# A change to a kernel

A Trainium2 kernel in raw Bass. Each change is traced through the code before it is run; then its result is given, and at the end why.

## The inputs

From the reference program:

~~~python
kernel_name = 'mk_flamingo_gated_d2_seqx_r8_d5ea69'
~~~

The reference program's inputs, by name, type and shape:

~~~text
x: float32 [64, 64, 128]
ctx_1024: float32 [64, 64, 128]
g_xattn: float32 [2]
g_ffn: float32 [2]
L0_xattn_wq_w: float32 [128, 1024]
L0_xattn_wq_b: float32 [1024]
L0_xattn_wk_w: float32 [128, 1024]
L0_xattn_wk_b: float32 [1024]
L0_xattn_wv_w: float32 [128, 1024]
L0_xattn_wv_b: float32 [1024]
L0_xattn_mk: float32 [1, 128, 1024]
L0_xattn_mv: float32 [1, 128, 1024]
L0_xattn_wo_w: float32 [1024, 128]
L0_xattn_wo_b: float32 [128]
L0_ffn_Wqkv: float32 [6, 128, 3072]
L0_ffn_q_scale: float32 [6, 64]
L0_ffn_k_scale: float32 [6, 64]
L0_ffn_Wo: float32 [6, 1024, 128]
L0_ffn_ln_g: float32 [6, 128]
L0_ffn_ln_b: float32 [6, 128]
L0_ffn_W1: float32 [6, 128, 682]
L0_ffn_b1: float32 [6, 682]
L0_ffn_W2: float32 [6, 341, 128]
L0_ffn_b2: float32 [6, 128]
L1_xattn_w_kv: float32 [128, 256]
L1_xattn_w_q: float32 [128, 128]
L1_xattn_w_la: float32 [128, 16]
L1_xattn_w_proj: float32 [128, 128]
L1_xattn_b_proj: float32 [128]
L1_xattn_att_weight: float32 [1]
L1_ffn_gate_w: float32 [8, 128]
L1_ffn_gate_bias: float32 [8]
L1_ffn_w1: float32 [8, 128, 128]
L1_ffn_w3: float32 [8, 128, 128]
L1_ffn_w2: float32 [8, 128, 128]
L1_ffn_sw1: float32 [256, 128]
L1_ffn_sw3: float32 [256, 128]
L1_ffn_sw2: float32 [128, 256]
~~~

## The kernel

This version passes the check below. Parts that the changes do not touch are left out, as marked.

~~~python
from contextlib import ExitStack
import concourse.bass as bass
from concourse import mybir
P = 128
B, S, D = 64, 64, 128
BT = P // S
NT = B // BT
H, DK = 16, 64
HP = H // 2
INNER = H * DK
MEM = 128
DEPTH = 6
# ... lines 13 to 41 left out
def build(nc, x, ctx, g_xattn, g_ffn, wq_w, wq_b, wk_w, wk_b, wv_w, wv_b, mk, mv, wo_w, wo_b,
# ... lines 43 to 45 left out
    with ExitStack() as stack:
        def sb(name, shape, dt=F32):
            return stack.enter_context(nc.sbuf_tensor(name, shape, dt))
        sems = {}
        def sem(name):
            if name not in sems:
                sems[name] = stack.enter_context(nc.semaphore(name))
            return sems[name]
# ... lines 54 to 60 left out
        ident = const("ident")
# ... lines 62 to 77 left out
        mkT = sb("mkT", [P, HP, MEM])
        mvn = sb("mvn", [P, INNER])
        qb = sb("qb", [P, HP])
        kb = sb("kb", [P, HP])
        vb = sb("vb", [P, 4, 2 * DK])
# ... lines 83 to 117 left out
        pj = [stack.enter_context(nc.psum_tensor(f"pj{i}", [P, 512], F32)) for i in range(2)]
        pt_ = stack.enter_context(nc.psum_tensor("turn", [P, 512], F32))
        sc = stack.enter_context(nc.psum_tensor("sc", [P, 1024], F32))
        pp = stack.enter_context(nc.psum_tensor("pp", [P, 512], F32))
# ... lines 122 to 125 left out
        qn = sb("qn", [P, 4, 512])
        U = [[bq[:, 1024 + 512 * i:1536 + 512 * i] for i in range(4)], [qn[:, i, :] for i in range(4)]]
# ... lines 128 to 132 left out
        fxn = sb("fxn", [P, FT * D])
        hT = sb("hT", [P, 2, 3, FT * P])
        ssc = sb("ssc", [P, 32])
        xh = sb("xh", [P, 32])
        ny = sb("ny", [P, 2, 32])
        nw = sb("nw", [P, 32])
        xsx = sb("xsx", [P, 2, 2, D])
        xcx = sb("xcx", [P, 2, 2, P])
        x_q = [bq[:, 1024 * i:1024 * i + 1024].rearrange("p (h t) -> p h t", h=HP) for i in range(2)]
# ... lines 142 to 151 stand in the diff
        def bc(ap, n):
            return ap.unsqueeze(len(ap.shape)).broadcast_to(list(ap.shape) + [n])
        def pbc(ap, n=P):
            return ap.partition_broadcast(n)
        s_ld = sem("loaded")
        loads = [0]
        ATT_LOADS = 4 * 16
        FFN_LOADS = (1 + 1 + 1 + 1 + 2 + 3 * 2) * 16
        wst1, wst3, wst2 = (w[:, :].rearrange("p (e d) -> p e d", e=NE) for w in (xq, xk, xv))
        sst = wqkv[:, 0:6 * P].rearrange("p (k e d) -> p k e d", k=3, e=2)
        eT = {1: mkn[:, :].rearrange("p (e d) -> p e d", e=NE), 3: mvn[:, :].rearrange("p (e d) -> p e d", e=NE),
              2: mkT[:, :, :]}
# ... lines 164 to 218 left out
        def past(eng, name, count):
            eng.wait_ge(sem(name), count + START)
        @block.sync
        def _(sp):
# ... lines 223 to 274 left out
            def shifted(dst, src, name):
                sp.dma_start(dst[:, :, 0:64], src[:, :, 0:64]).then_inc(sem(name), 16)
                for bb in range(BT):
                    r = bb * S
                    sp.dma_start(dst[r + 1:r + S, :, 64:D], src[r:r + S - 1, :, 64:D]).then_inc(sem(name), 16)
# ... lines 280 to 295 left out
            def x_tile(t, par):
                past(sp, "x_T", t - 1)
                past_waits(sp, "went_on")
                sp.dma_start(xsx[:, par, 0:1, :], Y[:, bass.ds(t, 1), :]).then_inc(sem("x_in%d" % par), 16)
                sp.dma_start(xsx[:, par, 1:2, :], CT[:, bass.ds(t, 1), :]).then_inc(sem("x_in%d" % par), 16)
# ... lines 301 to 328 left out
        def _(pool):
            def rsqrt_many(n):
                pool.wait_ge(sem("n_var"), n)
                nc.gpsimd.tensor_scalar(var[:, :], var[:, :], EPS, None, ALU.add).then_inc(sem("n_eps"), 1)
                pool.wait_ge(sem("n_eps"), n)
                nc.gpsimd.tensor_tensor(rstd[:, :], var[:, :], nhalf, ALU.pow).then_inc(sem("n_rstd"), 1)
            head_start(pool, "x_p", "d_un", "d_pr", "d_add", "d_nt", "f_eps", "f_rstd")
            nc.gpsimd.memset(xsd[:, :, :], 0.0)
            nc.gpsimd.memset(xsf[:, :, :, :], 0.0).then_inc(sem("edge"), 1)
            pool.wait_ge(sem("edge"), 1)
            nc.gpsimd.memset(hT[64:96, :, 2, :], 1.0).then_inc(sem("hT_one"), 1)
            pool.wait_ge(sem("hT_one"), 1)
            pool.wait_ge(s_ld, NLOAD)
            rsqrt_many(1)
# ... lines 343 to 357 stand in the diff
            def d_body(n, a, b, c):
                def unit(i):
                    if b:
                        if i == 0:
                            past(pool, "d_nt", b.g * 4 + 4)
                        uv = U[b.par][i].rearrange("p (h d) -> p h d", d=DK)
                        nc.gpsimd.tensor_tensor(uv, uv, bc(ny[:, b.par, 8 * i:8 * i + 8], DK), ALU.mult).then_inc(sem("d_un"), 1)
                def probs(p):
                    if c:
                        past(pool, "d_rc", c.g * 2 + (p + 1))
                        ev = e[:, p, :].rearrange("p (a t) -> p a t", t=S)
                        nc.gpsimd.tensor_tensor(ev, ev, bc(rc[:, p, 0:8], S), ALU.mult).then_inc(sem("d_pr"), 1)
                def turn_sum(i):
                    if a:
                        past(pool, "d_r", a.g * 4 + (i + 1))
                        nc.gpsimd.tensor_tensor(U[a.par][i], U[a.par][i], t2b[i % 2], ALU.add).then_inc(sem("d_add"), 1)
# ... lines 374 to 381 left out
                if a:
# ... lines 383 to 389 left out
                    nc.gpsimd.tensor_scalar(w, w, -0.5, 1.5, ALU.mult, ALU.add).then_inc(sem("d_nt"), 1)
# ... lines 391 to 393 left out
            def f_body(a, b, c, d):
                if a:
                    past(pool, "f_mv", a.g + 1)
                    nc.gpsimd.tensor_tensor(m2[:, 0:FT], var[:, 0:FT], const("eps")[:, 0:FT], ALU.add).then_inc(sem("f_eps"), 1)
# ... lines 398 to 405 left out
            def l_body(n, a, b, c, d):
                def second(g, h):
# ... lines 408 to 410 left out
                    nc.gpsimd.tensor_tensor(l_zb[h], l_e1[h], bc(h8(rc, 1, h), S), ALU.mult).then_inc(sem("l_z"), 1)
                def first(g, h):
                    nc.gpsimd.tensor_tensor(l_mb[h], l_e1[h], bc(h8(sm, 1, h), S), ALU.mult).then_inc(sem("l_m1"), 1)
                def mixture(g, h):
# ... lines 415 to 418 left out
                    nc.gpsimd.tensor_tensor(l_pb[h], l_mb[h], l_zb[h], ALU.add).then_inc(sem("l_p"), 1)
# ... lines 420 to 450 left out
        def _(act):
            head_start(act, "x_xc", "x_e", "x_c0", "x_oc", "d_xc", "d_sq", "d_ln", "d_rn", "d_vc", "d_tc", "d_e", "d_pc", "d_oc", "f_gl", "f_xT")
            act.wait_ge(s_ld, NLOAD)
            nc.scalar.activation(tg[:, :], gates[:, :], ACT.Tanh).then_inc(sem("tanh"), 1)
            for r in (slice(0, 64), slice(64, P)):
                for a2 in range(2):
                    nc.scalar.copy(foldb[r, a2 * 64:a2 * 64 + 64], ident[r, r])
            nc.scalar.copy(bandb[:, :, :], const("band").unsqueeze(1).broadcast_to([P, HP, S])).then_inc(sem("cast"), 1)
            for i in range(2):
# ... lines 460 to 499 stand in the diff
                    if a:
                        past(act, "d_ch", a.g * 4 + (i + 1))
                        past(act, "d_ss", a.g * 4 + (i - 1))
                        nc.scalar.activation(sqb[i % 2], pj[i % 2][:, :], ACT.Square).then_inc(sem("d_sq"), 1)
                def turned(i):
                    if b:
                        past(act, "d_tt", b.g * 4 + (i + 1))
                        if i == 0:
                            past(act, "d_s", b.g)
                        dst = (qT if i < 2 else kT)[:, (i % 2) * 4:(i % 2) * 4 + 4, :]
                        nc.scalar.copy(dst.rearrange("p h t -> p (h t)"), pt_[:, :]).then_inc(sem("d_tc"), 1)
                def probsT(p):
                    if c:
# ... lines 513 to 515 left out
                        nc.scalar.copy(pT[:, p, :], pp[:, :]).then_inc(sem("d_pc"), 1)
                def outT(a2):
                    if c:
# ... lines 519 to 522 left out
                        nc.scalar.copy(ov, po[a2][:, :].rearrange("p (q t) -> p q t", t=P)).then_inc(sem("d_oc"), 1)
                def values(bb):
                    if a:
# ... lines 526 to 528 left out
                        nc.scalar.copy(Vd[a.par][:, bb, :], pj[bb][:, :]).then_inc(sem("d_vc"), 1)
                def exps(p):
                    if b:
                        past(act, "d_sub", b.g * 2 + (p + 1))
                        nc.scalar.activation(e[:, p, :], e[:, p, :], ACT.Exp).then_inc(sem("d_e"), 1)
# ... lines 534 to 537 left out
                if n:
                    past(act, "d_xT", n.g + 1)
                    past(act, "d_vp", n.g * 2 - 2)
                    nc.scalar.copy(xcT[:, n.par, :], pt_[:, 0:P]).then_inc(sem("d_xc"), 1)
# ... lines 542 to 552 left out
                if a:
                    past(act, "d_ln", a.g + 1)
                    past(act, "d_un", a.g * 4 - 4)
                    nc.scalar.activation(ny[:, a.par, :], xh[:, :], ACT.Exp, scale=-0.5).then_inc(sem("d_rn"), 1)
# ... lines 557 to 560 left out
            def f_body(a, b, c, d):
                def gelu(j):
                    if c:
# ... lines 564 to 566 left out
                        nc.scalar.activation(e[0:n, j % 2, 0:256], pj[j % 2][0:n, 0:256], ACT.Gelu, bias=fb1[0:n, 1, j:j + 1]).then_inc(sem("f_gl"), 1)
                gelu(0)
                gelu(1)
                if b:
                    past(act, "f_xnT", b.g + 1)
                    past(act, "f_h", b.g * 3 - 3)
                    nc.scalar.activation(kT[:, 2 * b.par:2 * b.par + 2, :].rearrange("p a t -> p (a t)"), pp[:, 0:2 * P], ACT.Identity, scale=fg[:, 0:1], bias=fg[:, 1:2]).then_inc(sem("f_xT"), 1)
# ... lines 574 to 583 left out
            def l_body(n, a, b, c, d):
                def exp1(g, h):
                    act.wait_ge(sem("l_sub"), g * 2 + (h + 1))
                    nc.scalar.activation(l_e1[h], l_e1[h], ACT.Exp, scale=L1D ** -0.5).then_inc(sem("l_e"), 1)
                def exp2(g, h):
                    act.wait_ge(sem("l_sub2"), g * 2 + (h + 1))
                    nc.scalar.activation(l_zb[h], l_zb[h], ACT.Exp).then_inc(sem("l_e2"), 1)
                def turned(g, h):
                    u = g * 2 + h
                    act.wait_ge(sem("l_pt"), u + 1)
                    reaches(act, "l_pv", u - 1)
                    nc.scalar.copy(pT[:, h, :], pp[:, :]).then_inc(sem("l_ptc"), 1)
                if a:
# ... lines 597 to 599 left out
                    nc.scalar.copy(xcT[:, :, :].rearrange("p a t -> p (a t)"), pt_[:, 0:2 * P]).then_inc(sem("l_xcT"), 1)
                if d:
# ... lines 602 to 604 left out
                    nc.scalar.copy(oT[:, 0, :], po[0][:, 128:256]).then_inc(sem("l_oTc"), 1)
# ... lines 606 to 619 left out
                if a:
# ... lines 621 to 623 left out
                    nc.scalar.copy(CT[:, t, :], pt_[:, 3 * P:4 * P]).then_inc(sem("l_V"), 1)
                if n:
# ... lines 626 to 629 left out
                    nc.scalar.copy(xs[:, 1, :], CT[:, t, :]).then_inc(sem("l_in"), 1)
# ... lines 631 to 636 left out
                if a:
# ... lines 638 to 640 left out
                    nc.scalar.copy(GR[:, t, :], pt_[:, 2 * P:2 * P + L1H]).then_inc(sem("l_grc"), 1)
                if c:
# ... lines 643 to 645 left out
                    nc.scalar.copy(tmp[:, :], po[0][:, 0:P]).then_inc(sem("l_o"), 1)
# ... lines 647 to 655 left out
            nc.scalar.copy(egT[:, :], pp[:, 0:NE]).then_inc(sem("g_c"), 1)
            def r_body(a, b):
                if a:
# ... lines 659 to 661 left out
                    nc.scalar.copy(xcT[:, 0, :], pt_[:, 0:P]).then_inc(sem("r_xT"), 1)
                    act.wait_ge(sem("r_xT"), g + 1)
                    past_waits(act, "went_on")
                    nc.scalar.copy(CT[:, t, :], xcT[:, 0, :]).then_inc(sem("r_XT"), 1)
                if b:
                    g, _ = b
                    act.wait_ge(sem("r_mx"), g + 1)
                    nc.scalar.activation(ss[:, 0, :], ss[:, 1, :], ACT.Exp, bias=mx[:, 0, 0:1], accum_out=sm[:, 0, 0:1]).then_inc(sem("r_e"), 1)
# ... lines 670 to 676 left out
        def _(dve):
            def normalise(n, combine):
                with dve.Fori(0, NT // NB) as t:
                    if combine:
                        some = bass.ds(t * NB, NB)
                        nc.vector.scalar_tensor_tensor(X[:, some, :], Y[:, some, :], tg[:, 1:2], X[:, some, :], ALU.mult, ALU.add).then_inc(sem("n_x"), 1)
# ... lines 683 to 688 left out
                nc.vector.tensor_tensor(m2[:, :], st[:, :, 2], st[:, :, 5], ALU.add).then_inc(sem("n_1"), 1)
# ... lines 690 to 693 left out
                nc.vector.scalar_tensor_tensor(var[:, :], m2[:, :], 1.0 / D, dif[:, :], ALU.mult, ALU.add).then_inc(sem("n_var"), 1)
# ... lines 695 to 701 left out
            head_start(dve, "x_ev", "x_m", "x_r", "x_c1", "x_res", "d_r", "d_ss", "d_cl", "d_mx", "d_sub", "d_sm", "d_rc", "d_res",
                       "f_xn", "f_hT", "f_st", "f_ag", "f_mv")
            dve.wait_ge(s_ld, NLOAD)
            nc.vector.tensor_scalar(law[:, 1:2], law[:, 0:1], -1.0, 1.0, ALU.mult, ALU.add)
            dve.wait_ge(sem("tanh"), 1)
            nc.vector.tensor_scalar(xq[:, :], xq[:, :], DK ** -0.5, None, ALU.mult)
            nc.vector.tensor_scalar(qb[:, :], qb[:, :], DK ** -0.5, None, ALU.mult)
            normalise(1, False)
            def x_body(n, a, b, c):
                def plus_bias(what, i):
                    if a:
                        past(dve, "x_ch", a.g * 6 + (4 + i if what == "v" else 2 * i + "qk".index(what)) + 1)
                        hs = slice(4 * i, 4 * i + 4)
                        if what == "q":
                            if i == 0:
# ... lines 717 to 775 stand in the diff
            normalise(2, False)
            def d_body(n, a, b, c):
                def rope(i):
                    if a:
                        w = i // 2
                        past(dve, "d_sq", a.g * 4 + (i + 1))
                        past(dve, "d_tt", a.g * 4 + (i - 7))
                        past(dve, "d_add", a.g * 4 + (i - 1))
                        pv = pj[i % 2][:, :].rearrange("p (h d) -> p h d", d=DK)
                        t1v = U[a.par][i].rearrange("p (h d) -> p h d", d=DK)
                        t2v = t2b[i % 2].rearrange("p (h a d) -> p h a d", a=2, d=DK // 2)
                        swapped = pj[i % 2][:, :].rearrange("p (h a d) -> p h a d", a=2, d=DK // 2)[:, :, ::-1, :]
                        cos = rc_[:, w, :].unsqueeze(1).broadcast_to([P, 8, DK])
                        sin = rs_[:, w, :].rearrange("p (a d) -> p a d", a=2).unsqueeze(1).broadcast_to([P, 8, 2, DK // 2])
                        nc.vector.tensor_tensor(t1v, pv, cos, ALU.mult)
                        nc.vector.tensor_tensor(t2v, swapped, sin, ALU.mult).then_inc(sem("d_r"), 1)
                def square_sum(i):
                    if a:
                        past(dve, "d_sq", a.g * 4 + (i + 1))
                        nc.vector.tensor_reduce(ss[:, i, :], sqb[i % 2].rearrange("p (h d) -> p h d", d=DK), AX, ALU.add).then_inc(sem("d_ss"), 1)
# ... lines 796 to 800 left out
                def row_max(p):
                    if b:
                        past(dve, "d_s", b.g + 1)
                        sv = sc[:, p * 512:p * 512 + 512].rearrange("p (a t) -> p a t", t=S)
                        nc.vector.tensor_reduce(mx[:, p, 0:8], sv, AX, ALU.max).then_inc(sem("d_mx"), 1)
                def below_max(p):
                    if b:
                        past(dve, "d_mx", b.g * 2 + (p + 1))
                        past(dve, "d_pt", b.g * 2 + (p - 1))
                        sv = sc[:, p * 512:p * 512 + 512].rearrange("p (a t) -> p a t", t=S)
                        nc.vector.tensor_tensor(e[:, p, :].rearrange("p (a t) -> p a t", t=S), sv, bc(mx[:, p, 0:8], S), ALU.subtract).then_inc(sem("d_sub"), 1)
                def row_sum(p):
                    if b:
                        past(dve, "d_e", b.g * 2 + (p + 1))
                        nc.vector.tensor_reduce(sm[:, p, 0:8], e[:, p, :].rearrange("p (a t) -> p a t", t=S), AX, ALU.add).then_inc(sem("d_sm"), 1)
                def invert(p):
                    if b:
                        past(dve, "d_sm", b.g * 2 + (p + 1))
                        past(dve, "d_pr", b.g * 2 + (p - 1))
                        nc.vector.reciprocal(rc[:, p, 0:8], sm[:, p, 0:8]).then_inc(sem("d_rc"), 1)
# ... lines 821 to 837 left out
                if c:
                    past(dve, "d_wo", c.g + 1)
                    nc.vector.tensor_tensor(Y[:, c.t, :], pp[:, 0:D], Y[:, c.t, :], ALU.add).then_inc(sem("d_res"), 1)
            def f_body(a, b, c, d):
# ... lines 842 to 847 left out
                def gated(j):
                    if c:
# ... lines 850 to 853 left out
                        nc.vector.scalar_tensor_tensor(hT[0:n, c.par, j, :], pj[j % 2][0:n, 256:512], fb1[0:n, 0, j:j + 1], e[0:n, j % 2, 0:256], ALU.add, ALU.mult).then_inc(sem("f_hT"), 1)
# ... lines 855 to 868 left out
                if d:
                    past(dve, "f_y", d.g + 1)
                    ds = bass.ds(d.t * FT, FT)
                    nc.vector.tensor_tensor(Y[:, ds, :], sc[:, d.par * 512:d.par * 512 + 2 * D].rearrange("p (a d) -> p a d", a=2), Y[:, ds, :], ALU.add).then_inc(sem("y_ready"), FT)
# ... lines 873 to 892 left out
            def l_body(n, a, b, c, d):
                def max1(g, h):
# ... lines 895 to 900 left out
                    nc.vector.tensor_tensor(l_e1[h], scv, bc(h8(mx, 0, h), S), ALU.subtract).then_inc(sem("l_sub"), 1)
                def sum1(g, t, h):
                    u = g * 2 + h
                    dve.wait_ge(sem("l_e"), u + 1)
                    nc.vector.tensor_reduce(h8(sm, 0, h), l_e1[h], AX, ALU.add).then_inc(sem("l_sum"), 1)
# ... lines 906 to 911 left out
                def max2(g, h):
# ... lines 913 to 916 left out
                    nc.vector.tensor_tensor(l_zb[h], l_zb[h], bc(h8(mx, 1, h), S), ALU.subtract).then_inc(sem("l_sub2"), 1)
                def sum2(g, h):
# ... lines 919 to 921 left out
                    nc.vector.tensor_reduce(s2, l_zb[h], AX, ALU.add).then_inc(sem("l_sum2"), 1)
# ... lines 923 to 925 left out
                    nc.vector.scalar_tensor_tensor(l_zb[h], l_zb[h], law[:, 0:1], bc(r2, S), ALU.mult, ALU.mult).then_inc(sem("l_m2"), 1)
# ... lines 927 to 930 left out
                if a:
# ... lines 932 to 934 left out
                    nc.vector.tensor_copy(kT[:, 0, :], pj[0][:, P:2 * P]).then_inc(sem("l_kT"), 1)
                    reaches(dve, "l_s", g * 2)
                    nc.vector.tensor_copy(kT[:, 1, :], pj[0][:, 0:P]).then_inc(sem("l_qT"), 1)
                if d:
                    g, t = d
                    dve.wait_ge(sem("l_pr"), g + 1)
                    nc.vector.tensor_tensor(oT[:, 1, :], po[1][:, P:2 * P], lpb[:, :], ALU.add).then_inc(sem("l_tmp"), 1)
                if b:
                    sum1(*b, 0)
                if d:
                    g, t = d
                    dve.wait_ge(sem("l_tmp"), g + 1)
                    nc.vector.scalar_tensor_tensor(X[:, t, :], oT[:, 1, :], tg[:, 2:3], X[:, t, :], ALU.mult, ALU.add).then_inc(sem("l_res"), 1)
                if c:
                    sum2(c[0], 1)
                if a:
                    gv = pj[1][0:L1H, 0:P].rearrange("p (b t) -> p b t", b=BT)
                    nc.vector.tensor_reduce(l_gm[:, 0:2], gv, AX, ALU.max)
                    nc.vector.tensor_reduce(l_gm[:, 2:4], gv, AX, ALU.add).then_inc(sem("l_gm"), 1)
                if b:
                    max1(b[0], 1)
                if a:
                    g, _ = a
                    dve.wait_ge(sem("l_gm"), g + 1)
                    nc.vector.tensor_scalar(l_gm[:, 2:4], l_gm[:, 2:4], 0.5 / S, None, ALU.mult).then_inc(sem("l_g1"), 1)
                if a:
                    g, _ = a
                    dve.wait_ge(sem("l_g1"), g + 1)
                    nc.vector.scalar_tensor_tensor(l_gm[:, 4:6], l_gm[:, 0:2], 0.5, l_gm[:, 2:4], ALU.mult, ALU.add).then_inc(sem("l_g2"), 1)
                if a:
# ... lines 965 to 967 left out
                    nc.vector.tensor_copy(l_gb.rearrange("p (b s) -> p b s", b=BT), bc(l_gm[:, 4:6], S)).then_inc(sem("l_gb"), 1)
# ... lines 969 to 977 left out
            def r_body(a, b):
                if b:
# ... lines 980 to 988 left out
                    nc.vector.scalar_tensor_tensor(ss[:, 3, :], ss[:, 0, :], rc[:, 0, 0:1], egb[:, :], ALU.mult, ALU.add).then_inc(sem("r_sb"), 1)
# ... lines 990 to 1002 left out
                    nc.vector.tensor_tensor(G[:, t, :], rn[:, 1, :], rn[:, 2, :], ALU.add).then_inc(sem("r_g"), 1)
            pipeline(dve, NT, r_body)
            acc = oT[:, 0:MT, :]
            with dve.Fori(0, NM) as m:
# ... lines 1007 to 1011 left out
                for ex in range(NEX):
# ... lines 1013 to 1017 left out
                    if ex == 0:
                        nc.vector.tensor_tensor(acc, yv, bc(gt, D), ALU.mult).then_inc(sem("m_acc"), 1)
                        continue
                    av = qn[:, ex % 2, :].rearrange("p (a d) -> p a d", a=MT)
                    if ex < NE:
                        nc.vector.tensor_tensor(av, yv, bc(gt, D), ALU.mult).then_inc(sem("m_wy"), 1)
                        dve.wait_ge(sem("m_wy"), m * (NE - 1) + ex)
                    dve.wait_ge(sem("m_acc"), m * NEX + ex)
                    nc.vector.tensor_tensor(acc, av if ex < NE else yv, acc, ALU.add).then_inc(sem("m_acc"), 1)
                dve.wait_ge(sem("m_acc"), m * NEX + NEX)
                Xm = X[:, bass.ds(m * MT, MT), :]
                nc.vector.scalar_tensor_tensor(Xm, acc, tg[:, 3:4], Xm, ALU.mult, ALU.add).then_inc(sem("m_out"), 1)
        @block.tensor
        def _(pe):
            mm = nc.tensor.matmul
            head_start(pe, "x_T", "x_ch", "x_s", "x_t", "x_pv", "x_wo", "d_xT", "d_ch", "d_vp", "d_tt", "d_s", "d_pt", "d_pv", "d_wo", "f_h", "f_y", "f_xnT")
            pe.wait_ge(s_ld, NLOAD)
            for i in range(2):
                if i:
                    pe.wait_ge(sem("mk_c"), i)
                for j in range(4):
                    last = nc.tensor.transpose(pt_[:, j * P:j * P + P], mkn[:, (4 * i + j) * P:(4 * i + j + 1) * P], ident)
                last.then_inc(sem("mk_T"), 1)
            pe.wait_ge(sem("mk_c"), 2)
            def x_body(n, a, b, c):
# ... lines 1043 to 1072 stand in the diff
                        past(pe, "x_c0", tile.g * 4 + (s + 1))
                        past(pe, "x_c1", tile.g * 4 + (s + 1))
                        if s == 0:
                            past(pe, "x_ev", tile.g * 6 + 6)
                            past(pe, "x_oc", tile.g * 2)
                        past_waits(pe, "went_on")
                        c0 = s * P
                        for a2 in range(2):
                            for par in range(2):
                                h = 2 * (2 * s + a2) + par
                                mm(po[a2][par * 64:par * 64 + 64, c0:c0 + P], mvn[:, h * DK:h * DK + DK],
                                   x_pT[(s % 2) * 2 + par][:, a2 * 256:a2 * 256 + P], start=True, stop=False, skip_group_check=True)
                        for a2 in range(2):
                            r = slice(a2 * 64, a2 * 64 + 64)
                            for par in range(2):
                                for bb in range(BT):
                                    last = mm(po[a2][par * 64:par * 64 + 64, c0 + bb * 64:c0 + bb * 64 + 64],
                                              x_v[tile.par][r, bb, c0 + par * 64:c0 + par * 64 + 64],
                                              x_pT[(s % 2) * 2 + par][r, P + bb * 64:P + bb * 64 + 64], start=False, stop=True, skip_group_check=True)
                        last.then_inc(sem("x_pv"), 1)
                def chunk(what, i):
                    if a:
# ... lines 1095 to 1119 stand in the diff
                        past(pe, "x_c1", c.g * 4 + 3)
# ... lines 1121 to 1157 stand in the diff
            def d_body(n, a, b, c):
                def chunk(i):
                    if a:
                        if i == 0:
                            past(pe, "d_xc", a.g + 1)
                        if i < 2:
                            past(pe, "d_vc", a.g * 2 + (i - 1))
                        else:
                            past(pe, "d_r", a.g * 4 + (i - 1))
                        mm(pj[i % 2][:, :], xcT[:, a.par, :], wqkv[:, i * 512:i * 512 + 512], start=True, stop=True).then_inc(sem("d_ch"), 1)
                def values(bb):
                    if a:
                        past(pe, "d_r", a.g * 4 + (bb + 3))
                        wv = wqkv[:, 2 * INNER:3 * INNER].rearrange("p (q a c) -> p a q c", a=2, c=2 * DK)
                        for a2 in range(2):
                            last = mm(pj[bb][a2 * 64:a2 * 64 + 64, :].rearrange("p (q c) -> p q c", c=2 * DK), xcT[:, a.par, bb * 64:bb * 64 + 64], wv[:, a2], start=True, stop=True)
                        last.then_inc(sem("d_vp"), 1)
                def turn(i):
                    if b:
                        past(pe, "d_un", b.g * 4 + (i + 1))
                        if i == 2 and n:
                            past(pe, "d_xc", n.g + 1)
                        else:
                            past(pe, "d_tc", b.g * 4 + i)
                        for j in range(4):
                            last = nc.tensor.transpose(pt_[:, j * P:j * P + P], U[b.par][i][:, j * P:j * P + P], ident)
                        last.then_inc(sem("d_tt"), 1)
                def scores():
                    if b:
                        past(pe, "d_tc", b.g * 4 + 4)
                        past(pe, "d_sub", b.g * 2)
                        for par in range(2):
                            r = slice(par * 64, par * 64 + 64)
                            mm(sc[:, par * 512:par * 512 + 512], foldb[r, :], bandb[r, :, :].rearrange("p h t -> p (h t)"), start=True, stop=False, skip_group_check=True)
                        for hp in range(HP):
                            for par in range(2):
                                r = slice(par * 64, par * 64 + 64)
                                c0 = par * 512 + hp * S
                                for bb in range(BT):
                                    q = slice(bb * 64, bb * 64 + 64)
                                    last = mm(sc[q, c0:c0 + S], qT[r, hp, q], kT[r, hp, q], start=False, stop=True, skip_group_check=True)
                        last.then_inc(sem("d_s"), 1)
# ... lines 1200 to 1209 left out
                def pv():
                    if c:
                        past(pe, "d_pc", c.g * 2 + 2)
                        past(pe, "d_oc", c.g * 2)
                        past_waits(pe, "went_on")
                        for q in range(4):
                            for a2 in range(2):
                                r = slice(a2 * 64, a2 * 64 + 64)
                                for par in range(2):
                                    for bb in range(BT):
                                        c0 = q * P + bb * 64
                                        last = mm(po[a2][par * 64:par * 64 + 64, c0:c0 + 64],
                                                  Vd[c.par][r, bb, q * P + par * 64:q * P + par * 64 + 64],
                                                  pT[r, par, c0:c0 + 64], start=True, stop=True)
                        last.then_inc(sem("d_pv"), 1)
# ... lines 1225 to 1229 left out
                if n:
# ... lines 1231 to 1235 left out
                    nc.tensor.transpose(pt_[:, 0:P], xsd[:, n.par, :], ident).then_inc(sem("d_xT"), 1)
# ... lines 1237 to 1287 left out
            def l_body(n, a, b, c, d):
                def turn(h):
                    if c:
                        u = c[0] * 2 + h
                        pe.wait_ge(sem("l_p"), u + 1)
                        reaches(pe, "l_ptc", u)
                        for j in range(4):
                            last = nc.tensor.transpose(pp[:, j * P:j * P + P], e[:, 2 + h, j * P:j * P + P], ident)
                        last.then_inc(sem("l_pt"), 1)
                def pv(h):
                    if c:
                        g, _ = c
                        pe.wait_ge(sem("l_ptc"), g * 2 + (h + 1))
                        pe.wait_ge(sem("l_Vc"), g + 1)
                        if h == 0:
                            reaches(pe, "l_res", g)
                        for k in range(4 * h, 4 * h + 4):
                            for bb in range(BT):
                                q = slice(bb * 64, bb * 64 + 64)
                                last = mm(po[0][q, 2 * k * L1D:2 * (k + 1) * L1D], pT[:, h, (k % 4) * P + bb * 64:(k % 4) * P + bb * 64 + 64],
                                          l_vp[:, bb, k], start=True, stop=True)
                        last.then_inc(sem("l_pv"), 1)
                def scores(h):
                    if a:
                        g, _ = a
                        pe.wait_ge(sem("l_km"), g + 1)
                        pe.wait_ge(sem("l_qT"), g + 1)
                        reaches(pe, "l_sub", g * 2 + (h - 1))
                        past_waits(pe, "went_on")
                        r = slice(h * 64, h * 64 + 64)
                        for bb in range(BT):
                            q = slice(bb * 64, bb * 64 + 64)
                            last = mm(sc[q, h * 512:h * 512 + 512], kT[r, 1, q], l_km[r, bb], start=True, stop=True)
                        last.then_inc(sem("l_s"), 1)
# ... lines 1322 to 1329 left out
                if d:
                    pe.wait_ge(sem("l_o"), d[0] + 1)
                    nc.tensor.transpose(po[0][:, P:2 * P], tmp[:, :], ident).then_inc(sem("l_oT"), 1)
# ... lines 1333 to 1348 left out
                if d:
                    pe.wait_ge(sem("l_oTc"), d[0] + 1)
                    mm(po[1][:, P:2 * P], oT[:, 0, :], lpj[:, :], start=True, stop=True).then_inc(sem("l_pr"), 1)
# ... lines 1352 to 1356 left out
                if a:
# ... lines 1358 to 1360 left out
                    mm(pt_[:, 2 * P:2 * P + L1H], l_gb, ident[0:L1H, 0:L1H], start=True, stop=True).then_inc(sem("l_gr"), 1)
# ... lines 1362 to 1371 left out
            nc.tensor.transpose(pp[:, 0:NE], egw[:, :], ident[0:NE, 0:NE]).then_inc(sem("g_T"), 1)
            pe.wait_ge(sem("g_c"), 1)
            pe.wait_ge(sem("w_c"), len(TURN4))
            def r_body(a, b):
                if a:
# ... lines 1377 to 1379 left out
                    nc.tensor.transpose(pt_[:, 0:P], xs[:, 0, :], ident).then_inc(sem("r_T"), 1)
# ... lines 1381 to 1429 left out
    for name, sc in (("q", scale), ("k", f(1.0) / scale)):
# ... lines 1431 to 1455 left out
~~~

## The check

Each version is built for the chip and then run in the instruction-level simulator with its race detector on. The run must end, and the outputs must be finite and agree with the reference within bounds. A version can fail by a data race, a semaphore race, a deadlock, NaN or inf, wrong values, a read of memory that it has not written, or a refusal by the build. The simulator fills memory that was never written with NaN and refuses most reads of bytes that still belong to an earlier tile. The race detector takes semaphore waits and drains, with what follows from them, as order. Queue order serves between TensorE's matmuls and transposes, except in the row-tile case below; on another engine it does not order a compute instruction's write after an earlier compute instruction's read, whatever the distance. It also counts as data races, when nothing orders them, two engines on one PSUM bank and 32-partition quadrant, reads included; two matmuls from different row tiles of one tiling mode into one bank and quadrant; and two Pool instructions in which different Q7 cores both read or both write the same 16 partitions, the cores being counted from each operand's start partition. A wait on an engine's compute instruction covers its earlier compute instructions. Most reads of SBUF or PSUM bytes last written under another tensor's name are refused, padding included.

## Change 1, to the kernel above

~~~diff
--- before.py
+++ after.py
@@ -142,10 +142,11 @@
         x_k = [kT, bq[:, 2048:3072].rearrange("p (h t) -> p h t", h=HP)]
         x_v = [V, bq[:, 3072:4096].rearrange("p (b n) -> p b n", b=BT)]
         x_pT = [pT[:, 0, 0:384], pT[:, 1, 0:384], sqb[0][:, 0:384], sqb[1][:, 0:384]]
-        x_nm = sb("x_nm", [P, 4, 2])
-        x_sm = sb("x_sm", [P, 4, 2])
-        x_rc = sb("x_rc", [P, 4, 2])
-        x_turn = [pp, pt_]
+        x_nm = sb("x_nm", [P, 8, 2])
+        x_sm = sb("x_sm", [P, 8, 2])
+        x_rc = sb("x_rc", [P, 8, 2])
+        x_e = [e[:, i, 0:384] for i in range(4)] + [qn[:, i, 0:384] for i in range(4)]
+        x_sc = [[sc[:, 0:384], sc[:, 512:896]], [pt_[:, 0:384], pj[1][:, 0:384]]]
         xd = x.rearrange("b s d -> (b s) d").rearrange("(i p) d -> p i d", p=P)
         cd = ctx.rearrange("b s d -> (b s) d").rearrange("(i p) d -> p i d", p=P)
         od = out.rearrange("b s d -> (b s) d").rearrange("(i p) d -> p i d", p=P)
@@ -343,15 +344,16 @@
             def x_body(n, a, b, c):
                 def probs(tile, s):
                     for par in range(2):
-                        k = (s % 2) * 2 + par
-                        past(pool, "x_r", tile.g * 8 + (2 * s + par + 1))
-                        ev = e[:, k, 0:384].rearrange("p (a t) -> p a t", a=2)
+                        k = s * 2 + par
+                        past(pool, "x_r", tile.g * 8 + (k + 1))
+                        ev = x_e[k].rearrange("p (a t) -> p a t", a=2)
                         nc.gpsimd.tensor_tensor(ev, ev, bc(x_rc[:, k, :], 192), ALU.mult).then_inc(sem("x_p"), 1)
                 if c:
+                    probs(c, 2)
                     probs(c, 3)
                 if b:
-                    for s in range(3):
-                        probs(b, s)
+                    probs(b, 0)
+                    probs(b, 1)
             stream(pool, NT, x_body, 0, 0, 4)
             rsqrt_many(2)
             pool.wait_ge(sem("n_y"), 2)
@@ -460,40 +462,43 @@
                 act.wait_ge(sem("mk_T"), i + 1)
                 nc.scalar.copy(mkT[:, 4 * i:4 * i + 4, :].rearrange("p h m -> p (h m)"), pt_[:, :]).then_inc(sem("mk_c"), 1)
             def x_body(n, a, b, c):
-                def exps(s):
-                    for par in range(2):
-                        k = (s % 2) * 2 + par
-                        past(act, "x_m", b.g * 8 + (2 * s + par + 1))
-                        past(act, "x_t", b.g * 8 + (2 * s + par - 3))
+                def exps(s, par):
+                    if b:
+                        k = s * 2 + par
+                        past(act, "x_m", b.g * 8 + (k + 1))
+                        past(act, "x_t", b.g * 8 + (k - 7))
                         for a2 in range(2):
-                            last = nc.scalar.activation(e[:, k, a2 * 192:a2 * 192 + 192], sc[:, par * 512 + a2 * 192:par * 512 + a2 * 192 + 192], ACT.Exp,
+                            h = slice(a2 * 192, a2 * 192 + 192)
+                            last = nc.scalar.activation(x_e[k][:, h], x_sc[s % 2][par][:, h], ACT.Exp,
                                                         bias=x_nm[:, k, a2:a2 + 1], accum_out=x_sm[:, k, a2:a2 + 1])
                         last.then_inc(sem("x_e"), 1)
                 def turned(tile, s):
-                    past(act, "x_t", tile.g * 8 + (2 * s + 1))
-                    past(act, "x_pv", tile.g * 4 + (s - 1))
-                    nc.scalar.copy(x_pT[(s % 2) * 2], pp[:, 0:384]).then_inc(sem("x_c0"), 1)
-                if c:
-                    turned(c, 3)
+                    if tile:
+                        past(act, "x_t", tile.g * 8 + (2 * s + 1))
+                        past(act, "x_pv", tile.g * 4 + (s - 1))
+                        nc.scalar.copy(x_pT[(s % 2) * 2], pp[:, 0:384]).then_inc(sem("x_c0"), 1)
+                turned(c, 2)
+                exps(0, 0)
                 if n:
                     past(act, "x_T", n.g + 1)
                     past(act, "x_ch", n.g * 6 - 6)
-                    nc.scalar.copy(xcx[:, n.par, :, :].rearrange("p a t -> p (a t)"), pt_[:, 0:2 * P]).then_inc(sem("x_xc"), 1)
-                if b:
-                    exps(0)
-                    turned(b, 0)
-                    exps(1)
+                    nc.scalar.copy(xcx[:, n.par, :, :].rearrange("p a t -> p (a t)"), pp[:, 0:2 * P]).then_inc(sem("x_xc"), 1)
+                turned(c, 3)
+                exps(0, 1)
+                exps(1, 0)
+                turned(b, 0)
+                exps(1, 1)
                 if c:
                     past(act, "x_pv", c.g * 4 + 4)
                     past(act, "x_wo", c.g)
                     for a2 in range(2):
                         ov = oT[:, :, :].rearrange("p (q a) t -> p a q t", a=2)[:, a2]
                         nc.scalar.copy(ov, po[a2][:, :].rearrange("p (q t) -> p q t", t=P)).then_inc(sem("x_oc"), 1)
-                if b:
-                    exps(2)
-                    turned(b, 1)
-                    exps(3)
-                    turned(b, 2)
+                turned(b, 1)
+                exps(2, 0)
+                exps(2, 1)
+                exps(3, 0)
+                exps(3, 1)
             stream(act, NT, x_body, 0, 0, 4)
             def d_body(n, a, b, c):
                 def square(i):
@@ -717,59 +722,58 @@
                                 past(dve, "x_s", a.g * 4 - 4)
                             nc.vector.tensor_tensor(x_q[a.par][:, hs, :], pj[0][:, :].rearrange("p (h t) -> p h t", h=4), bc(qb[:, hs], P), ALU.add).then_inc(sem("x_ev"), 1)
                         elif what == "k":
-                            nc.vector.tensor_tensor(x_k[a.par][:, hs, :], pj[1][:, :].rearrange("p (h t) -> p h t", h=4), bc(kb[:, hs], P), ALU.add).then_inc(sem("x_ev"), 1)
+                            nc.vector.tensor_tensor(x_k[a.par][:, hs, :], pj[0][:, :].rearrange("p (h t) -> p h t", h=4), bc(kb[:, hs], P), ALU.add).then_inc(sem("x_ev"), 1)
                         else:
                             if i == 0:
                                 past(dve, "x_pv", a.g * 4 - 4)
-                            nc.vector.tensor_tensor(x_v[a.par][:, i, :], pj[i][:, :], vb[:, :, :].rearrange("p q c -> p (q c)"), ALU.add).then_inc(sem("x_ev"), 1)
+                            nc.vector.tensor_tensor(x_v[a.par][:, i, :], pj[0][:, :], vb[:, :, :].rearrange("p q c -> p (q c)"), ALU.add).then_inc(sem("x_ev"), 1)
                 def row_max(s, par):
                     if b:
-                        if par == 0:
-                            past(dve, "x_s", b.g * 4 + (s + 1))
-                        k = (s % 2) * 2 + par
-                        sv = sc[:, par * 512:par * 512 + 384].rearrange("p (a t) -> p a t", a=2)
+                        past(dve, "x_s", b.g * 4 + (s + 1))
+                        k = s * 2 + par
+                        sv = x_sc[s % 2][par].rearrange("p (a t) -> p a t", a=2)
                         nc.vector.tensor_reduce(x_nm[:, k, :], sv, AX, ALU.max, negate=True).then_inc(sem("x_m"), 1)
                 def invert(s, par):
                     if b:
-                        k = (s % 2) * 2 + par
-                        past(dve, "x_e", b.g * 8 + (2 * s + par + 1))
+                        k = s * 2 + par
+                        past(dve, "x_e", b.g * 8 + (k + 1))
                         nc.vector.reciprocal(x_rc[:, k, :], x_sm[:, k, :]).then_inc(sem("x_r"), 1)
                 def turned(tile, s):
                     if tile:
                         past(dve, "x_t", tile.g * 8 + (2 * s + 2))
                         past(dve, "x_pv", tile.g * 4 + (s - 1))
-                        nc.vector.tensor_copy(x_pT[(s % 2) * 2 + 1], pt_[:, 0:384]).then_inc(sem("x_c1"), 1)
+                        nc.vector.tensor_copy(x_pT[(s % 2) * 2 + 1], pp[:, 0:384]).then_inc(sem("x_c1"), 1)
+                plus_bias("q", 0)
                 row_max(0, 0)
+                turned(c, 2)
                 row_max(0, 1)
-                plus_bias("q", 0)
-                turned(c, 3)
+                row_max(1, 0)
+                row_max(1, 1)
                 invert(0, 0)
                 plus_bias("k", 0)
+                turned(c, 3)
                 invert(0, 1)
-                row_max(1, 0)
-                row_max(1, 1)
                 plus_bias("q", 1)
+                row_max(2, 0)
+                plus_bias("k", 1)
+                invert(1, 0)
                 turned(b, 0)
-                invert(1, 0)
+                row_max(2, 1)
                 invert(1, 1)
-                row_max(2, 0)
-                row_max(2, 1)
+                plus_bias("v", 0)
+                plus_bias("v", 1)
+                invert(2, 0)
+                row_max(3, 0)
+                row_max(3, 1)
+                turned(b, 1)
                 if c:
                     past(dve, "x_wo", c.g + 1)
                     nc.vector.tensor_tensor(tmp[:, :], pj[0][:, 0:D], ob[:, :], ALU.add).then_inc(sem("x_tmp"), 1)
-                plus_bias("k", 1)
+                invert(2, 1)
+                invert(3, 0)
                 if c:
                     dve.wait_ge(sem("x_tmp"), c.g + 1)
                     nc.vector.scalar_tensor_tensor(X[:, c.t, :], tmp[:, :], tg[:, 0:1], X[:, c.t, :], ALU.mult, ALU.add).then_inc(sem("x_res"), 1)
-                invert(2, 0)
-                invert(2, 1)
-                row_max(3, 0)
-                row_max(3, 1)
-                turned(b, 1)
-                plus_bias("v", 0)
-                invert(3, 0)
-                plus_bias("v", 1)
-                turned(b, 2)
                 invert(3, 1)
             stream(dve, NT, x_body, 0, 0, 4)
             past(dve, "x_res", NT)
@@ -1043,30 +1047,33 @@
                 def scores(s):
                     if b:
                         past(pe, "x_ev", b.g * 6 + (2 * (s // 2) + 2))
-                        past(pe, "x_e", b.g * 8 + 2 * s)
+                        past(pe, "x_e", b.g * 8 + (2 * s - 2))
                         past_waits(pe, "went_on")
                         for a2 in range(2):
                             for par in range(2):
                                 r = slice(par * 64, par * 64 + 64)
-                                c0 = par * 512 + a2 * 256
-                                mm(sc[:, c0:c0 + MEM], x_q[b.par][r, 2 * s + a2, :], mkT[r, 2 * s + a2, :], start=True, stop=True)
+                                c0 = a2 * 256
+                                mm(x_sc[s % 2][par][:, c0:c0 + MEM], x_q[b.par][r, 2 * s + a2, :], mkT[r, 2 * s + a2, :], start=True, stop=True)
                         for a2 in range(2):
                             for par in range(2):
                                 r = slice(par * 64, par * 64 + 64)
-                                c0 = par * 512 + MEM + a2 * S
+                                c0 = MEM + a2 * S
                                 for bb in range(BT):
                                     q = slice(bb * 64, bb * 64 + 64)
-                                    last = mm(sc[q, c0:c0 + S], x_q[b.par][r, 2 * s + a2, q], x_k[b.par][r, 2 * s + a2, q], start=True, stop=True)
+                                    last = mm(x_sc[s % 2][par][q, c0:c0 + S], x_q[b.par][r, 2 * s + a2, q], x_k[b.par][r, 2 * s + a2, q], start=True, stop=True)
                         last.then_inc(sem("x_s"), 1)
                 def turn(tile, s, par):
                     if tile:
-                        k = (s % 2) * 2 + par
-                        past(pe, "x_p", tile.g * 8 + (2 * s + par + 1))
-                        past(pe, "x_c%d" % par, tile.g * 4 + s)
-                        if s == 3 and par and n:
-                            past(pe, "x_xc", n.g + 1)
+                        k = s * 2 + par
+                        past(pe, "x_p", tile.g * 8 + (k + 1))
+                        if par:
+                            past(pe, "x_c0", tile.g * 4 + (s + 1))
+                        else:
+                            past(pe, "x_c1", tile.g * 4 + s)
+                            if s == 3 and n:
+                                past(pe, "x_xc", n.g + 1)
                         for j in range(3):
-                            last = nc.tensor.transpose(x_turn[par][:, j * P:j * P + P], e[:, k, j * P:j * P + P], ident)
+                            last = nc.tensor.transpose(pp[:, j * P:j * P + P], x_e[k][:, j * P:j * P + P], ident)
                         last.then_inc(sem("x_t"), 1)
                 def pv(tile, s):
                     if tile:
@@ -1095,25 +1102,25 @@
                         if what == "q" and i == 0:
                             past(pe, "x_xc", a.g + 1)
                         if what == "v":
-                            if i == 0 and c:
-                                past(pe, "x_res", c.g + 1)
-                            else:
-                                past(pe, "x_ev", a.g * 6 + 3 + i)
+                            past(pe, "x_ev", a.g * 6 + 4 + i)
                             wv = xv[:, :].rearrange("p (q a c) -> p a q c", a=2, c=2 * DK)
                             for a2 in range(2):
-                                last = mm(pj[i][a2 * 64:a2 * 64 + 64, :].rearrange("p (q c) -> p q c", c=2 * DK), xcx[:, a.par, 1, i * 64:i * 64 + 64], wv[:, a2], start=True, stop=True)
+                                last = mm(pj[0][a2 * 64:a2 * 64 + 64, :].rearrange("p (q c) -> p q c", c=2 * DK), xcx[:, a.par, 1, i * 64:i * 64 + 64], wv[:, a2], start=True, stop=True)
                         else:
                             j, w = ("qk".index(what), (xq, xk)["qk".index(what)])
-                            if i == 0:
-                                past(pe, "x_ev", a.g * 6 - 1 + j)
-                            else:
-                                past(pe, "x_ev", a.g * 6 + 1 + j)
+                            past(pe, "x_ev", a.g * 6 + (2 * i + j))
+                            if i == 0 and j == 0:
+                                past(pe, "x_res", a.g - 2)
                             for k in range(4):
                                 o = (4 * i + k) * P
-                                last = mm(pj[j][:, k * P:k * P + P], w[:, o:o + P], xcx[:, a.par, j, :], start=True, stop=True)
+                                last = mm(pj[0][:, k * P:k * P + P], w[:, o:o + P], xcx[:, a.par, j, :], start=True, stop=True)
                         last.then_inc(sem("x_ch"), 1)
                 scores(0)
-                turn(c, 3, 0)
+                turn(c, 2, 0)
+                chunk("q", 0)
+                pv(c, 1)
+                turn(c, 2, 1)
+                scores(1)
                 if n:
                     pe.wait_ge(sem("x_in%d" % n.par), n.half * 32 + 32)
                     if c:
@@ -1121,37 +1128,33 @@
                     else:
                         past(pe, "x_xc", n.g)
                     for i in range(2):
-                        last = nc.tensor.transpose(pt_[:, i * P:i * P + P], xsx[:, n.par, i, :], ident)
+                        last = nc.tensor.transpose(pp[:, i * P:i * P + P], xsx[:, n.par, i, :], ident)
                     last.then_inc(sem("x_T"), 1)
-                chunk("q", 0)
                 chunk("k", 0)
+                turn(c, 3, 0)
                 pv(c, 2)
                 turn(c, 3, 1)
-                scores(1)
+                chunk("q", 1)
                 turn(b, 0, 0)
-                chunk("q", 1)
+                scores(2)
+                chunk("k", 1)
+                turn(b, 0, 1)
                 pv(c, 3)
-                turn(b, 0, 1)
-                chunk("k", 1)
-                scores(2)
+                chunk("v", 0)
+                scores(3)
                 turn(b, 1, 0)
+                chunk("v", 1)
                 pv(b, 0)
+                turn(b, 1, 1)
                 if c:
                     past(pe, "x_oc", c.g * 2 + 2)
                     if a:
-                        past(pe, "x_ev", a.g * 6 + 3)
+                        past(pe, "x_ev", a.g * 6 + 6)
                     else:
                         past(pe, "x_res", c.g)
                     for k in range(HP):
                         last = mm(pj[0][:, 0:D], oT[:, k, :], xo[:, k, :], start=(k == 0), stop=(k == HP - 1))
                     last.then_inc(sem("x_wo"), 1)
-                turn(b, 1, 1)
-                scores(3)
-                turn(b, 2, 0)
-                chunk("v", 0)
-                chunk("v", 1)
-                turn(b, 2, 1)
-                pv(b, 1)
             stream(pe, NT, x_body, 0, 0, 4)
             pe.wait_ge(sem("cast"), 1)
             past(pe, "x_res", NT)
~~~

### Trace

1. Hunks in order.
 - Buffers: `x_nm`, `x_sm`, `x_rc` grow from 4 to 8 slots. `x_e` is four slots in `e` and four in `qn`. `x_sc` gives even s the two `sc` banks and odd s the `pt_` and `pj[1]` banks. `x_turn` goes.
 - Pool: slot k = 2s+par; c does s=2,3 and b does s=0,1.
 - Act: `exps(s, par)` is split and reads `x_sc`; `x_xc` reads `pp`; the order is new.
 - Vector: all biases read `pj[0]`, both turns read `pp`, and the order is new.
 - Tensor `scores`, `turn`: x_e count 2s-2, all turns into `pp`, new x_c0/x_c1/x_xc waits.
 - Tensor `chunk`: all into `pj[0]`, new x_ev and x_res counts.
 - Tensor order: x_T goes into `pp`; s=2 and s=3 of a tile move to stage c.

2. Stage distances. `x_ch >= n.g*6-6` protects `xcx[n.par]`, last read by tile n-2, so a = n-1. `x_s >= a.g*4-4` protects `x_q[a.par]`, read by tile a-2. v waits `x_pv >= a.g*4-4`, and the new `x_res >= a.g-2` names the wo of the body before (tile a-3). So body T has n=T, a=T-1, b=T-2, c=T-3, the missing ones being None, as the `if c: ... else: past(pe, "x_xc", n.g)` arm shows. NT is 32.

3. Score banks. Layout inside a slice: mem at 0:128 and 256:384, local at 128:192 and 192:256, as before. Do row tiles share a bank? par 0 goes to `sc` bank 0 or `pt_`, par 1 to `sc` bank 1 or `pj[1]`, so they never do. Bank reuse: `scores(s)` follows the exps of s-2, whose count is 8b+2(s-2)+2 = 8b+2s-2, exactly the new wait. For s=0 that is 8(b-1)+6, tile b-1's s=2. Each exp waited on x_m, so row_max is covered too. At the first use of `pt_`, `mk_c >= 2` has been waited.

4. `pj[0]`. Chunks q0,k0,q1,k1,v0,v1 wait x_ev 6a+0 to 6a+5, one eviction behind each. wo waits 6a+6. The next q0 adds `x_res >= a.g-2`, for body 5 (a=4) count 2, tile 1's residual, which is body 4's c. With a None, wo waits `x_res >= c.g`, the previous residual. Closed.

5. Slots. `exps` on slot k waits x_t 8b+k-7 = 8(b-1)+k+1, the last turn of that slot; x_t follows x_p, x_r and x_e, so `x_sm` is free too. `x_nm[k]` is rewritten after the previous tile's invert waited on its x_e. `x_rc[0]` is rewritten after `turned(c, 2)` waited x_t 8c+6; later slots are likewise covered. `x_pT`: `turned(b, 1)` waits x_pv 4b, which is `pv(c, 3)`, issued earlier on Tensor. The `qn` slots are next shown in use in the d phase, after x_res NT, which follows wo and thus every x turn. Whether an omitted line uses `qn` in this phase cannot be seen.

6. Deadlock, steady body. Tensor `scores(2)` needs x_e 8b+2, which Act gives before `turned(b, 0)`. DVE k1 comes after `row_max(2,0)`, and Tensor issues scores(2) before chunk k1. `scores(3)` needs x_e 8b+4, given by `exps(1, 1)` before Act waits x_pv 4c+4. `pv(c, 3)` precedes chunk v0. `pv(b, 0)` needs x_oc 2b, which needs only `pv(c, 3)`. v1 needs v0's eviction, and before that DVE has only `invert(1, 1)`. `invert(2, 0)` needs `exps(2, 0)`, which follows `turned(b, 1)` and so turn(b,1,0), already issued. No cycle appears.

7. `pp` in a full body. Tensor writes: turn(c,2,0), turn(c,2,1), x_T(n), turn(c,3,0), turn(c,3,1), turn(b,0,0), and so on. The par 1 turn waits x_c0 4g+s+1. x_T waits `x_c1 >= c.g*4+3`, the DVE read of (c,2). turn(c,3,0) waits `x_xc >= n.g+1`. turn(b,0,0) waits x_c1 4b, the read of (c,3). With a c, each writer follows the last reader.

8. `pp` in body 2: n=2, a=1, b=0, c=None. Tensor issues scores(0), q0, scores(1), x_T for tile 2 into `pp[:, 0:2*P]`, k0, q1, then turn(b,0,0) into `pp[:, 0:384]`. turn(c,3,0), the one holder of the x_xc wait, does nothing. What orders turn(b,0,0) after Act's `nc.scalar.copy(xcx..., pp[:, 0:2 * P])`? Its waits are x_p >= 1 and x_c1 >= 0; the second holds from the start.

9. Following x_p >= 1: Pool slot 0 needs x_r 1, DVE `invert(0, 0)` needs x_e 1, and that is Act's `exps(0, 0)`. The new Act order is `exps(0, 0)`, then the x_xc copy, then `exps(0, 1)`. Coverage reaches only earlier Act instructions, so the copy is not included.

10. Other routes to that copy. k0 waits x_ev 7 and q1 waits x_ev 8. DVE evicts k0 after `invert(0, 0)` but before `invert(0, 1)`, the first wait on an x_e after the copy. Evicting q1 would cover it, but only chunk k1 waits for that, and k1 comes after the turn. The chunks read `xcx` of tile 1, so q0's x_xc wait has count 2, not 3. scores(1) waits x_e 0. Scores(2), with x_e 2, is issued after the turn. No printed wait closes the gap. The old code had turn(b,0,1) into `pt_` behind x_p 2, whose x_e came after the copy; the new order loses that chain.

11. The conflict is therefore a TensorE write and a ScalarE read of one bank, all quadrants, with no order, on overlapping columns. The Trainium skill's PSUM page treats two engines in one bank and quadrant at once as a collision. Even if the copy finishes early in simulated time, the race detector needs waits as order. Bodies 0 and 1 have no b, so body 2 is the first place.

12. Weighing: counts for score banks, `pj[0]`, slots and the steady-state `pp` rotation hold, and no deadlock appears. The fault is in the prologue body where n and b exist and c does not: tile 2's transposed input in `pp` may be overwritten by the first turn of tile 0. The forecast is a data race on `pp`, ahead of any value error.

Verdict before the run: it fails with a data race (chance of passing: 6 in 100).

### Result

The version failed with a data race.

~~~text
PsumBankConflict: PSUM bank conflict (core 0): PE WRITE(pp) and the earlier Activation READ(pp) both use PSUM bank 5, partitions 0-31, and nothing orders them: the earlier instruction is Activation instruction #13 and engine PE is only synchronized with Activation instructions through #12.
Prior Instruction I-2118 : ACT TensorCopy wait:S[x_ch]>=22 out=[dt.float32@xcx_set:[[512, 128], [1, 256]]] in=[dt.float32@pp_set:[[512, 128], [1, 256]]]  update:S[x_xc]++1
Current Instruction I-7201 :  PE Matmult wait:S[x_c1]>=16 out=[dt.float32@pp_set:[[512, 128], [1, 128]]] in=[dt.float32@K_set:[[788, 128], [1, 128]], dt.float32@e_set:[[2048, 128], [1, 128]]] start_tensor_calc=True stop_tensor_calc=True is_transpose=True tile_size=(128, 128) tile_position=(0, 0) 
~~~

## Trying a fix

Steps 8 to 10 found this. The Activation copy waiting x_ch>=22 is tile 2's x_xc copy, 2*6-6 with START 16; the PE transpose waiting x_c1>=16 is turn(b, 0, 0) of tile 0. Activation #13 lies outside the cover through #12. That turn must itself wait for x_xc.

~~~diff
--- before.py
+++ after.py
@@ -1071,5 +1071,5 @@
                         else:
                             past(pe, "x_c1", tile.g * 4 + s)
-                            if s == 3 and n:
+                            if s in (0, 3) and n:
                                 past(pe, "x_xc", n.g + 1)
                         for j in range(3):
~~~

With c absent, turn(b, 0, 0) now waits x_xc n.g+1, so the write to pp follows the copy. With c present, turn(c, 3, 0) already took that wait. The copy needs only x_T, issued earlier on Tensor, and x_ch 6n-6, the previous tile's chunks, so no cycle arises. Later turns keep their x_c0 and x_c1 order. The remaining risk is a second fault hidden behind this one, such as a use of qn in a left-out line. Chance of passing: 86 in 100.

The patched version passed the check.

The run confirms that the wait closes the reported race and that no further fault shows; no chip ran the patched version. It cures the fault. Issuing the copy before `exps(0, 0)` was another place, not run. "the previous tile's chunks" is false: 6n-6 ends with tile n-2's. "needs only" overlooks `exps(0, 0)`, ahead in Act's queue.

## Why change 1 failed

The deciding rule is that two engines on one PSUM bank and quadrant need an order. It comes from the check and from the PSUM page of the Trainium skill. By that page a chip is exposed: an overlap raises a collision and spoils the read, and a late copy would take turned probabilities as input. Whether they meet in time is not run. Before the change, the chain that step 10 names protected `pt_`.

The trace in hindsight. Steps 8 to 10 decided it. A side remark in step 6 is false: "before that DVE has only `invert(1, 1)`". Between the k1 and v0 evictions stand `invert(1, 0)`, `turned(b, 0)`, `row_max(2, 1)` and `invert(1, 1)`; their producers are issued before chunk v0, so no cycle follows. The same step says that `x_oc` "needs only `pv(c, 3)`", which is also false: the copies wait `x_wo` c.g too, given in the body before, and `turned(b, 0)` and `exps(1, 1)` stand ahead of them in Act's queue. What these need is issued before `pv(b, 0)`, so this closes no cycle either. Step 1 is also wrong to say that s=2 and s=3 of a tile move to stage c: the s=3 turns and the `pv` of s=2 and s=3 were there before, the change moves the s=2 turns and the `pv` of s=1, and the scores stay in stage b; the forecast does not rest on this. Step 5 left open whether an omitted line uses `qn`; the patched version settles that for the check, along with the counts for score banks and `pj[0]`.

To carry over. When a software pipeline moves two uses into one PSUM bank, list writer and last reader for the filling and draining bodies too, and check that a wait hung on one stage's work is not skipped, where it is still needed, while that stage is None.
